# A change to a kernel

A Trainium2 kernel in raw Bass. Each change is traced through the code before it is run; then its result is given, and at the end why.

## The inputs

From the reference program:

~~~python
kernel_name = 'mk_vit_tower_d2_tok_img1024_r4_205bd2'
~~~

The reference program's inputs, by name, type and shape:

~~~text
x: float32 [16, 3, 96, 96]
L0_tok_W_lin: float32 [256, 768]
L0_tok_b_lin: float32 [256]
L0_tok_class_token: float32 [1, 1, 256]
L0_tok_position_embeddings: float32 [1, 37, 256]
L0_attn_Wq: float32 [256, 256]
L0_attn_Wk: float32 [256, 256]
L0_attn_Wv: float32 [256, 256]
L0_attn_Wo: float32 [256, 256]
L0_ffn_w_freq_real: float32 [256, 256]
L0_ffn_w_freq_imag: float32 [256, 256]
L0_ffn_bias: float32 [256]
L1_attn_in_proj_w: float32 [1024, 256]
L1_attn_conv_w: float32 [512, 64, 4]
L1_attn_conv_b: float32 [512]
L1_attn_ln_g: float32 [512]
L1_attn_ln_b: float32 [512]
L1_attn_fc_w: float32 [256, 512]
L1_attn_fc_b: float32 [256]
L1_attn_cproj_w: float32 [512, 256]
L1_attn_cproj_b: float32 [512]
L1_attn_out_w: float32 [256, 512]
L1_ffn_Wr: float32 [256, 16]
L1_ffn_br: float32 [16]
L1_ffn_W1: float32 [16, 256, 1024]
L1_ffn_b1: float32 [16, 1024]
L1_ffn_W2: float32 [16, 1024, 256]
L1_ffn_b2: float32 [16, 256]
~~~

## The kernel

This version passes the check below. Parts that the changes do not touch are left out, as marked.

~~~python
import numpy as np
import concourse.bass as bass
from concourse import mybir
from contextlib import ExitStack
F32 = mybir.dt.float32
BF16 = mybir.dt.bfloat16
I32 = mybir.dt.int32
ALU = mybir.AluOpType
ACT = mybir.ActivationFunctionType
AX = mybir.AxisListType
P = 128
IMAGES = 16
SEQ = 37
TOKENS = IMAGES * SEQ
HALF = TOKENS // 2
D = 256
DB = D // P
PATCH = 768
PB = PATCH // P
HEADS = 16
HD = D // HEADS
HPB = HEADS // DB
INNER = 512
IB = INNER // P
TAPS = 4
PADSEQ = SEQ + TAPS - 1
EPS = 1e-5
EXPERTS = 16
HIDDEN = 1024
HB = HIDDEN // P
PAIRS = 2 * TOKENS
TILES = EXPERTS + (PAIRS - EXPERTS) // P
AHEAD = 2
SLOTS = (TILES + AHEAD + 1) * P
ROWS = [P, P, P, P, TOKENS - 4 * P]
RT = len(ROWS)
LIMITS = (TOKENS - 1) // P + 1
WCOLS = DB * HIDDEN + HB * D + HB
RING = 4
ATT = [(h * HALF + o, n) for h in range(2) for o, n in ((0, 111), (111, 111), (222, 74))]
UNITS = [(t, b) for t in range(len(ATT)) for b in range(4)]
AW = 111
PAIRW = 3 * HD
CONST = {}
def _columns():
    at = 0
    for name, n in (("cos", SEQ), ("sin", SEQ), ("headmask", HPB), ("ident", P), ("means", P), ("ones", P),
                    ("tri", P), ("attmask", AW), ("tri16", EXPERTS + 1), ("slots16", RT * EXPERTS),
                    ("limits", LIMITS), ("iota16", EXPERTS)):
        CONST[name] = (at, n)
        at += n
    return at
NCONST = _columns()
VEC = {}
def _vcolumns():
    at = 0
    for name, n in (("ffn_bias", DB), ("conv_b", IB), ("ln_g", IB), ("ln_b", IB), ("fc_b", DB),
                    ("cproj_b", IB)):
        VEC[name] = (at, n)
        at += n
    return at
NVEC = _vcolumns()
def _jobs():
    def each(name, h, blocks):
        return [(name, h, m) for m in range(blocks)]
    v = [("spec_a", part, j) for part in range(2) for j in range(DB)]
    v += [("mean", 0, 0), ("mean", 0, 1)] + [("spec_m", d) for d in range(DB)]
    v += [(x, h, m, r) for h in range(2) for m in range(DB) for x in ("q", "k") for r in range(2)]
    v += [("fc_bias",)] + [("score", u) for u in range(len(UNITS))]
    v += each("wo", 0, DB) + [("mean", 1, 0)] + each("ffn", 0, DB)
    v += [("wo", 1, 0), ("mean", 2, 0), ("wo", 1, 1), ("mean", 1, 1)] + each("inh", 0, IB)
    v += each("ffn", 1, DB) + [("mean", 2, 1)] + each("inh", 1, IB)
    v += each("conv", 0, IB) + [("conv", 1, 0), ("mean", 3, 0)] + each("conv", 1, IB)[1:]
    v += each("fc", 0, DB) + [("mean", 3, 1)] + each("cproj", 0, IB)
    v += [("fc", 1, 0)] + each("out", 0, DB) + [("fc", 1, 1), ("mean", 4, 0)]
    v += each("cproj", 1, IB) + each("out", 1, DB) + [("mean", 4, 1)]
    v += [("logits",), ("count",), ("slots",), ("starts",), ("gt", 0), ("gt", 1)]
    v += [("b2", t) for t in range(RT)]
    a = each("tok", 0, DB) + each("tok", 1, DB) + [("var", 0, 0), ("var", 0, 1)]
    a += [("v", t) for t in range(len(ATT))]
    a += [("pt", u) for u in range(len(UNITS))]
    a += [("var", 1, 0), ("var", 2, 0), ("var", 1, 1)] + each("gate", 0, IB)
    a += [("var", 2, 1)] + each("gate", 1, IB) + [("var", 3, 0), ("var", 3, 1), ("var", 4, 0)]
    a += [("hrow", t) for t in range(RT - 1)] + [("var", 4, 1), ("hrow", RT - 1)]
    a += [("xrow", t) for t in range(RT)]
    return v, a
NORMS = [(0, 0), (0, 1), (1, 0), (2, 0), (1, 1), (2, 1), (3, 0), (3, 1), (4, 0), (4, 1)]
NORMALISED = [(0, 0), (0, 1), (2, 0), (2, 1), (4, 0), (4, 1)]
VJOBS, AJOBS = _jobs()
VNUM = {k: n for n, k in enumerate(VJOBS)}
ANUM = {k: n for n, k in enumerate(AJOBS)}
VBANKS = ABANKS = 3
def vit_tower_kernel(nc, patches, spec_w, spec_c, tok_w, tok_add, tok_sel, attn_w, consts, vecs,
                     inproj_w, conv_w, fc_w, cproj_w, out_w, router_w, router_b, experts, b2,
                     out):
    ctx = ExitStack()
    with ctx:
        def sb(name, shape, dt=F32):
            return ctx.enter_context(nc.sbuf_tensor(name, shape, dt))
        def sem(name):
            return ctx.enter_context(nc.semaphore(name))
        slot_rows = nc.dram_tensor("slot_rows", [SLOTS, D], F32).ap()
        cst = sb("cst", [P, NCONST])
        vec = sb("vec", [P, NVEC])
# ... lines 105 to 108 left out
        parts, at = [], 0
# ... lines 110 to 112 left out
        tokw, inw, convw, fcw, cprojw = parts
# ... lines 114 to 120 left out
        routerw = sb("routerw", [P, DB, EXPERTS])
        routerb = sb("routerb", [1, EXPERTS])
# ... lines 123 to 126 left out
        sc = patchm[0:AW, 0:8 * AW].rearrange("p (x n) -> p x n", x=2)
        pr = patchm[0:AW, 8 * AW:24 * AW].rearrange("p (x n) -> p x n", x=4)
        prT = patchm[0:AW, 24 * AW:32 * AW].rearrange("p (x n) -> p x n", x=2)
        res = patchm[:, 0:IB * TOKENS].rearrange("p (k n) -> p k n", k=IB)
        base = patchm[:, 0:RT * D].rearrange("p (t c) -> p t c", t=RT)
        xrow = patchm[:, RT * D:2 * RT * D].rearrange("p (t c) -> p t c", t=RT)
        vals = spec[0:AW, 0:len(ATT) * HEADS // 2 * PAIRW].rearrange("p (t a n) -> p t a n", t=len(ATT), n=PAIRW)
        gate = spec[:, 0:IB * TOKENS].rearrange("p (k n) -> p k n", k=IB)
        got = spec[:, 0:RT * D].rearrange("p (t c) -> p t c", t=RT)
        got2 = spec[:, RT * D:2 * RT * D].rearrange("p (t c) -> p t c", t=RT)
        keym = sb("keym", [P, 2 * IB * HALF])
        sq = keym[:, :].rearrange("p (h k n) -> p h k n", h=2, k=IB)
        kheads = wexp[:, 1:4, :].rearrange("p u c -> p (u c)")[:, 0:HEADS * TOKENS].rearrange(
            "p (m e n) -> p m e n", m=DB, e=HPB)
        hid = keym[:, 0:HB * P].rearrange("p (m n) -> p m n", m=HB)
        hpad = attnm[:, 0:IB * IMAGES * PADSEQ].rearrange("p (k i s) -> p k i s", k=IB, i=IMAGES)
        hT = sb("hT", [P, DB, TOKENS])
        xn = sb("xn", [P, DB, TOKENS])
        fcs = xn
        cen = sb("cen", [P, IB, TOKENS])
        qT = cen[:, 0:2, :]
        oT = cen[:, 2:4, :]
        std = sb("std", [P, 2, HALF])
        rstd = sb("rstd", [P, 2, HALF])
        fcb = sb("fcb", [P, DB])
        eps = sb("eps", [P, 1])
        spa = sb("spa", [P, 2, DB, D])
        specm = sb("specm", [P, DB, D])
        kr = sb("kr", [P, DB, HALF])
        rot1 = sb("rot1", [P, HALF])
        rot2 = sb("rot2", [P, HALF])
        identb = sb("identb", [P, P], BF16)
        maskb = sb("maskb", [AW, 4, AW], BF16)
        trib = sb("trib", [P, P], BF16)
# ... lines 161 to 164 left out
        psums = sb("psums", [AW, 2, 4])
        rden = sb("rden", [AW, 2, 4])
        prob = sb("prob", [P, RT, EXPERTS])
        rtmp = sb("rtmp", [P, RT, EXPERTS])
        pick = sb("pick", [P, 2, RT, EXPERTS])
        both = sb("both", [P, RT, EXPERTS], BF16)
        ptmp = sb("ptmp", [P, 2, RT, EXPERTS])
        gates = sb("gates", [P, RT, EXPERTS])
        slotv = sb("slotv", [P, RT, EXPERTS])
        red = sb("red", [P, 5, RT])
# ... lines 175 to 181 left out
        zeros = ysb[:, :]
        def c(name, rows=P):
            at, n = CONST[name]
            return cst[0:rows, at:at + n]
        def vcol(name, m):
            at, _ = VEC[name]
            return vec[:, at + m:at + m + 1]
        bank = [ctx.enter_context(nc.psum_tensor(f"bank{i}", [P, 512], F32)) for i in range(8)]
        vbank, abank, obank = bank[0:3], bank[3:6], bank[6:8]
        xs_bank, up_bank_a, up_bank_b, y_bank = bank[2], bank[3], bank[0], bank[6]
        def vb(key):
            return vbank[VNUM[key] % VBANKS]
        def ab(key):
            return abank[ANUM[key] % ABANKS]
        const_in, spec_in, tok_in, attn_in, rest_in = (
            sem(n) for n in ("const_in", "spec_in", "tok_in", "attn_in", "rest_in"))
        v_full, v_read = sem("v_full"), sem("v_read")
        a_full, a_read = sem("a_full"), sem("a_read")
        squared = sem("squared")
        xn_ready = sem("xn_ready")
# ... lines 202 to 206 left out
        zeros_ready = sem("zeros_ready")
        bf16_consts = sem("bf16_consts")
        q_ready = sem("q_ready")
        probs_ready = sem("probs_ready")
        sums_ready = sem("sums_ready")
        probs_normal = sem("probs_normal")
        pv_done = sem("pv_done")
        o_ready = sem("o_ready")
        dve_step = sem("dve_step")
        fc_folded = sem("fc_folded")
        fc_divided = sem("fc_divided")
        fc_ready = sem("fc_ready")
        shifted = sem("shifted")
        exped = sem("exped")
        picked = sem("picked")
        slots_ready = sem("slots_ready")
        scattered = sem("scattered")
        w_in = [sem(f"w_in{i}") for i in range(RING)]
        xs_first = [sem(f"xs_first{i}") for i in range(AHEAD)]
# ... lines 226 to 238 left out
        def tiles_of(eng, e):
            return (eng.value_load(starts[0:1, bass.ds(e, 1)], min_val=0, max_val=TILES - 1),
                    eng.value_load(starts[0:1, bass.ds(e + 1, 1)], min_val=1, max_val=TILES))
# ... lines 242 to 272 left out
            def expert(e, u, following):
                first, end = tiles_of(sp, e)
                with sp.Fori(first, end) as j:
                    sp.wait_ge(xs_turned, j + (AHEAD + 1))
                    sp.dma_start(xs[:, AHEAD, :], slot_rows[bass.ds((j + (AHEAD + 1)) * P, P), :]).then_inc(xs_in, 16)
                    sp.wait_ge(y_ready, j + 1)
                    sp.dma_start(slot_rows[bass.ds(j * P, P), :], ysb[:, :]).then_inc(y_out, 16)
                if following is not None:
                    sp.dma_start(wexp[:, u, :], experts[bass.ds(following, 1)].rearrange("o p c -> (o p) c")
                                 ).then_inc(w_in[u], 16)
                return end
# ... lines 284 to 333 left out
        def _(pe):
            order = {"v": 0, "a": 0}
            def fill(key):
                if key in VNUM:
                    n = VNUM[key]
                    assert n == order["v"], (key, n, order)
                    order["v"] += 1
                    if n >= VBANKS:
                        pe.wait_ge(v_read, n - VBANKS + 1)
                    return vb(key)
                n = ANUM[key]
                assert n == order["a"], (key, n, order)
                order["a"] += 1
                if n >= ABANKS:
                    pe.wait_ge(a_read, n - ABANKS + 1)
                return ab(key)
            def linear(key, dst, lhs, rhs, more=None):
                pairs = list(zip(lhs, rhs)) + (more or [])
                for k, (l, r) in enumerate(pairs):
                    mm = nc.tensor.matmul(dst, l, r, start=k == 0, stop=k == len(pairs) - 1)
                mm.then_inc(v_full if key in VNUM else a_full, 1)
            def cols(h):
                return slice(h * HALF, (h + 1) * HALF)
            ident, means = c("ident"), c("means")
            def mean(n, h, src, blocks):
                linear(("mean", n, h), fill(("mean", n, h))[:, 0:HALF], [means] * blocks,
                       [src[:, k, cols(h)] for k in range(blocks)])
            def var(n, h, blocks):
                b = fill(("var", n, h))
                pe.wait_ge(squared, NORMS.index((n, h)) + 1)
                linear(("var", n, h), b[:, 0:HALF], [means] * blocks, [sq[:, h, k, :] for k in range(blocks)])
            def read_out(*key):
                if key in VNUM:
                    pe.wait_ge(v_read, VNUM[key] + 1)
                else:
                    pe.wait_ge(a_read, ANUM[key] + 1)
            def dense(name, h, blocks, w, src, depth, first=0):
                for m in blocks:
                    linear((name, h, m), fill((name, h, m))[:, 0:HALF],
                           [w[:, k, first + m * P:first + (m + 1) * P] for k in range(depth)],
                           [src[:, k, cols(h)] for k in range(depth)])
# ... lines 375 to 385 left out
            def spec_m(d):
                b = fill(("spec_m", d))
                ds = slice(d * P, (d + 1) * P)
                linear(("spec_m", d), b[:, 0:D],
                       [spa[:, part, k, ds] for part in range(2) for k in range(DB)],
                       [f[:, k, :] for f in (co, ns) for k in range(DB)])
            pe.wait_ge(tok_in, 64)
            def tok(h, m):
                b = fill(("tok", h, m))
                ms = slice(m * P, (m + 1) * P)
                linear(("tok", h, m), b[:, 0:HALF], [tokw[:, k, ms] for k in range(PB)],
                       [xpatch[:, k, cols(h)] for k in range(PB)],
                       [(tokadd[:, ms], toksel[:, :])])
# ... lines 399 to 413 left out
            for h in range(2):
                pe.wait_ge(xn_ready, h + 1)
                for m in range(DB):
                    ms = slice(m * P, (m + 1) * P)
# ... lines 418 to 424 left out
                    c0, n = ATT[t]
                    linear(("v", t), fill(("v", t))[0:n, 0:D], [xn[:, k, c0:c0 + n] for k in range(DB)],
                           [attnw[:, 4, k, :] for k in range(DB)])
            pe.wait_ge(rest_in, 9 * 16)
            b = fill(("fc_bias",))
            for m in range(DB):
                for k in range(IB):
                    mm = nc.tensor.matmul(b[:, m:m + 1], fcw[:, k, m * P:(m + 1) * P], vcol("ln_b", k),
                                          start=k == 0, stop=k == IB - 1)
            mm.then_inc(v_full, 1)
            pe.wait_ge(bf16_consts, 2)
            for u in range(len(UNITS) + 4):
                if u < len(UNITS):
                    t, four = UNITS[u]
                    c0, n = ATT[t]
                    if four == 0 and t in (0, 3):
                        pe.wait_ge(k_split, 2 + 2 * (t // 3))
                        pe.wait_ge(q_ready, 2 + 2 * (t // 3))
                    b = fill(("score", u))
# ... lines 444 to 446 left out
                    nc.tensor.matmul(b[0:n, 0:4 * n].rearrange("p (a q) -> p a q", a=4), qT[:, m, c0:c0 + n],
                                     kheads[:, m, e:e + 4, c0:c0 + n],
                                     start=False, stop=True).then_inc(v_full, 1)
                if 0 <= u - 3 < len(UNITS):
                    w = u - 3
# ... lines 452 to 454 left out
                    for a in range(4):
                        mm = nc.tensor.transpose(b[0:n, a * n:(a + 1) * n], pr[0:n, w % 4, a * n:(a + 1) * n],
                                                 ident[0:n, 0:n])
                    mm.then_inc(a_full, 1)
                if 0 <= u - 4 < len(UNITS):
                    w = u - 4
                    t, four = UNITS[w]
                    n = ATT[t][1]
                    pe.wait_ge(a_read, ANUM["pt", w] + 1)
                    if four == 0 and t >= 2:
                        pe.wait_ge(o_ready, t - 1)
# ... lines 466 to 500 left out
            dense("inh", 1, range(IB), inw, cen, DB)
            pe.wait_ge(xn_ready, NORMALISED.index((2, 1)) + 1)
            dense("gate", 1, range(IB), inw, xn, DB, INNER)
            def conv(h, m):
                read_out("inh", h, m)
                linear(("conv", h, m), fill(("conv", h, m))[:, 0:HALF].rearrange("p (i s) -> p i s", s=SEQ),
                       [convw[:, m, tap, :] for tap in range(TAPS)],
                       [hpad[:, m, 8 * h:8 * h + 8, tap:tap + SEQ] for tap in range(TAPS)])
# ... lines 509 to 523 left out
            var(3, 1, IB)
            dense("cproj", 0, [3], cprojw, fcs, DB)
            dense("fc", 1, [0], fcw, cen, IB)
            read_out("cproj", 0, 3)
            dense("out", 0, range(DB), outw, cen, IB)
            dense("fc", 1, [1], fcw, cen, IB)
            read_out("out", 0, 1)
            mean(4, 0, hT, DB)
            pe.wait_ge(fc_ready, 2 * DB)
            dense("cproj", 1, [0, 1], cprojw, fcs, DB)
            var(4, 0, DB)
            dense("cproj", 1, [2, 3], cprojw, fcs, DB)
            def rows(name, src, t):
                b = fill((name, t))
                for m in range(DB):
                    mm = nc.tensor.transpose(b[0:ROWS[t], m * P:(m + 1) * P],
                                             src[:, m, t * P:t * P + ROWS[t]], ident)
                mm.then_inc(a_full, 1)
            read_out("cproj", 1, 3)
            rows("hrow", hT, 0)
            dense("out", 1, range(DB), outw, cen, IB)
            rows("hrow", hT, 1)
            read_out("out", 1, 1)
            mean(4, 1, hT, DB)
            rows("hrow", hT, 2)
            rows("hrow", hT, 3)
            var(4, 1, DB)
            rows("hrow", hT, 4)
            rows("xrow", xn, 0)
            rows("xrow", xn, 1)
            b = fill(("logits",))
            for t in range(RT):
                if t == HALF // P:
                    pe.wait_ge(xn_ready, len(NORMALISED))
                ts = slice(t * P, t * P + ROWS[t])
                es = slice(t * EXPERTS, (t + 1) * EXPERTS)
                if ROWS[t] < P:
                    nc.tensor.matmul(b[:, es], c("ones", 1), routerb[:, :], start=True, stop=True)
                nc.tensor.matmul(b[0:ROWS[t], es], c("ones", 1)[:, 0:ROWS[t]], routerb[:, :], start=True, stop=False)
                for k in range(DB):
                    mm = nc.tensor.matmul(b[0:ROWS[t], es], xn[:, k, ts], routerw[:, k, :],
                                          start=False, stop=k == DB - 1)
            mm.then_inc(v_full, 1)
            for t in range(2, RT):
                rows("xrow", xn, t)
            pe.wait_ge(picked, 1)
            b = fill(("count",))
            for t in range(RT):
                mm = nc.tensor.matmul(b[0:EXPERTS, 0:1], both[0:ROWS[t], t, :], onesb[0:ROWS[t], 0:1],
                                      start=t == 0, stop=t == RT - 1)
            mm.then_inc(v_full, 1)
            b = fill(("slots",))[:, 0:RT * EXPERTS]
            nc.tensor.matmul(b, trib[:, :], both[:, :, :].rearrange("p t e -> p (t e)"), start=True, stop=False)
            for t in range(RT - 1):
# ... lines 578 to 581 left out
            for k in range(LIMITS):
                mm = nc.tensor.matmul(b, over[:, k, :], slots16b[:, :], start=False, stop=k == LIMITS - 1)
            mm.then_inc(v_full, 1)
            linear(("starts",), fill(("starts",))[:, 0:EXPERTS + 1], [over[:, k, :] for k in range(LIMITS)],
                   [tri16b[:, :]] * LIMITS)
            pe.wait_ge(picked, 3)
            for g in range(2):
                b = fill(("gt", g))
                for t in ((0, 1, 2, 3), (4,))[g]:
                    mm = nc.tensor.transpose(b[0:EXPERTS, (t % 4) * P:(t % 4 + 1) * P], gates[:, t, :], ident)
                mm.then_inc(v_full, 1)
            for t in range(RT):
                b = fill(("b2", t))
                pe.wait_ge(v_read, VNUM["gt", t // 4] + 1)
                linear(("b2", t), b[0:ROWS[t], 0:D], [gT[:, t * P:t * P + ROWS[t]]], [b2s[:, :]])
            pe.wait_ge(v_read, len(VJOBS))
            pe.wait_ge(a_read, len(AJOBS))
            def turn(rows, j):
                for k in range(DB):
                    mm = nc.tensor.transpose(xs_bank[:, k * P:(k + 1) * P], rows[:, k * P:(k + 1) * P], ident)
                mm.then_inc(xs_turned, 1)
            for j in range(AHEAD):
                pe.wait_ge(xs_first[j], 16)
# ... lines 605 to 608 left out
            with pe.Fori(0, EXPERTS // RING) as g:
                for u in range(RING):
# ... lines 611 to 613 left out
                    with pe.Fori(first, end) as j:
                        pe.wait_ge(w_in[u], g * 16 + 16)
                        pe.wait_ge(xs_copied, j + 1)
                        for up_bank, full, m0 in ((up_bank_a, up_a, 0), (up_bank_b, up_b, 4)):
                            for i in range(4):
                                m = m0 + i
                                for k in range(DB):
                                    mm = nc.tensor.matmul(
                                        up_bank[:, i * P:(i + 1) * P], w1[:, k, m * P:(m + 1) * P],
                                        xsT[:, bass.ds(j, 1), k, :].rearrange("p j n -> p (j n)"),
                                        start=k == 0, stop=k == DB - 1)
                            mm.then_inc(full, 1)
                        pe.wait_ge(xs_in, j * 16 + 16)
                        pe.wait_ge(xs_copied, j + AHEAD)
                        turn(xs[:, AHEAD, :], j)
                        pe.wait_ge(relu_a, j + 1)
                        for m in range(HB):
                            if m == HB // 2:
                                pe.wait_ge(relu_b, j + 1)
                            mm = nc.tensor.matmul(y_bank[:, 0:D], hid[:, m, :], w2[:, m, :],
                                                  start=m == 0, stop=m == HB - 1)
                        mm.then_inc(down, 1)
        @block.scalar
        def _(act):
            def take(key):
                act.wait_ge(a_full, ANUM[key] + 1)
                return ab(key)
            def cols(h):
                return slice(h * HALF, (h + 1) * HALF)
            def square(n, h, blocks):
                act.wait_ge(v_read, VNUM["mean", n, h] + 1)
                nc.scalar.activation(sq[:, h, 0:blocks, :], cen[:, 0:blocks, cols(h)], ACT.Square
                                     ).then_inc(squared, 1)
            def deviation(n, h, blocks):
                nc.scalar.activation(std[:, h, :], take(("var", n, h))[:, 0:HALF], ACT.Sqrt, bias=eps[:, :],
                                     scale=D / (blocks * P)).then_inc(a_read, 1)
            def gates_of(h):
                for m in range(IB):
                    nc.scalar.activation(gate[:, m, cols(h)], take(("gate", h, m))[:, 0:HALF], ACT.Silu
                                         ).then_inc(a_read, 1)
            def fc_of(h):
                for m in range(DB):
                    act.wait_ge(fc_divided, DB * h + m + 1)
                    nc.scalar.activation(fcs[:, m, cols(h)], (rot1, rot2)[m][:, :], ACT.Silu,
                                         bias=fcb[:, m:m + 1]).then_inc(fc_ready, 1)
            def rows(name, dst, t):
                nc.scalar.activation(dst[0:ROWS[t], t, :], take((name, t))[0:ROWS[t], 0:D], ACT.Copy
                                     ).then_inc(a_read, 1)
            for h in range(2):
                for m in range(DB):
                    b = take(("tok", h, m))
                    nc.scalar.activation(hT[:, m, cols(h)], b[:, 0:HALF], ACT.Copy).then_inc(a_read, 1)
            act.wait_ge(eps_ready, 1)
            square(0, 0, DB)
            deviation(0, 0, DB)
            square(0, 1, DB)
            deviation(0, 1, DB)
            act.wait_ge(const_in, 16)
            def split_keys(h, m, heads):
                act.wait_ge(k_rotated, 2 * h + m + 1)
                for e in heads:
                    kk = nc.scalar.activation(kheads[:, m, e, cols(h)], kr[:, m, :], ACT.Copy,
                                              scale=c("headmask")[:, e:e + 1])
                if e == HPB - 1:
                    kk.then_inc(k_split, 1)
            for m in range(DB):
                split_keys(0, m, range(HPB))
            act.wait_ge(vals_zero, 1)
            for t, (c0, n) in enumerate(ATT):
                b = take(("v", t))
                values = b[0:n, 0:D].rearrange("p (a x d) -> p a x d", x=2, d=HD)
                nc.scalar.activation(vals[0:n, t, :, 0:HD], values[:, :, 0, :], ACT.Copy)
                nc.scalar.activation(vals[0:n, t, :, 2 * HD:3 * HD], values[:, :, 1, :], ACT.Copy).then_inc(a_read, 1)
            for u in range(len(UNITS) + 4):
                if u < len(UNITS):
                    n = ATT[UNITS[u][0]][1]
                    act.wait_ge(v_read, VNUM["score", u] + 1)
                    if u >= 4:
                        act.wait_ge(a_full, ANUM["pt", u - 4] + 1)
                    nc.scalar.activation(pr[0:n, u % 4, 0:4 * n], sc[0:n, u % 2, 0:4 * n], ACT.Exp,
                                         scale=HD ** -0.5).then_inc(probs_ready, 1)
                if 0 <= u - 3 < len(UNITS):
                    w = u - 3
                    n = ATT[UNITS[w][0]][1]
                    b = take(("pt", w))
                    if w >= 2:
                        act.wait_ge(pv_done, w - 1)
                    nc.scalar.activation(prT[0:n, w % 2, 0:4 * n], b[0:n, 0:4 * n], ACT.Copy).then_inc(a_read, 1)
                if u < DB * HPB // 2:
                    split_keys(1, 2 * u // HPB, range(2 * u % HPB, 2 * u % HPB + 2))
                if 0 <= u - 4 < len(UNITS) and UNITS[u - 4][1] == 3:
                    t = UNITS[u - 4][0]
                    c0, n = ATT[t]
                    act.wait_ge(pv_done, u - 3)
                    nc.scalar.activation(oT[:, :, c0:c0 + n],
                                         obank[t % 2][:, 0:2 * n].rearrange("p (m n) -> p m n", m=2),
                                         ACT.Copy).then_inc(o_ready, 1)
                if u == len(UNITS) + 1:
                    square(1, 0, DB)
# ... lines 713 to 720 left out
            deviation(2, 1, DB)
            gates_of(1)
            square(3, 0, IB)
            deviation(3, 0, IB)
            fc_of(0)
            square(3, 1, IB)
            deviation(3, 1, IB)
            fc_of(1)
            square(4, 0, DB)
            deviation(4, 0, DB)
            for t in range(RT - 1):
                rows("hrow", base, t)
                if t == 1:
                    square(4, 1, DB)
            deviation(4, 1, DB)
            rows("hrow", base, RT - 1)
            for t in range(RT):
                rows("xrow", xrow, t)
            act.wait_ge(shifted, 1)
            nc.scalar.activation(rtmp[:, :, :], prob[:, :, :], ACT.Exp).then_inc(exped, 1)
            act.wait_ge(slots_ready, 2)
            with act.Fori(0, EXPERTS // RING) as g:
                for u in range(RING):
                    b1 = wexp[:, u, WCOLS - HB:WCOLS]
                    first, end = tiles_of(act, g * RING + u)
                    with act.Fori(first, end) as j:
                        act.wait_ge(up_a, j + 1)
                        for i in range(4):
                            r = nc.scalar.activation(hid[:, i, :], up_bank_a[:, i * P:(i + 1) * P], ACT.Relu,
                                                     bias=b1[:, i:i + 1])
                        r.then_inc(relu_a, 1)
                        act.wait_ge(down, j + 1)
                        act.wait_ge(y_out, j * 16 + 16)
                        nc.scalar.activation(ysb[:, :], y_bank[:, 0:D], ACT.Copy).then_inc(y_ready, 1)
        @block.vector
        def _(dve):
            steps = [0]
            def then(ins):
                steps[0] += 1
                ins.then_inc(dve_step, 1)
                dve.wait_ge(dve_step, steps[0])
            def take(key):
                dve.wait_ge(v_full, VNUM[key] + 1)
                return vb(key)
            def cols(h):
                return slice(h * HALF, (h + 1) * HALF)
            def centre(n, h, x, blocks):
                b = take(("mean", n, h))
                nc.vector.scalar_tensor_tensor(
                    out=cen[:, 0:blocks, cols(h)], in0=b[:, 0:HALF].unsqueeze(1).to_broadcast([P, blocks, HALF]),
                    scalar=-D / (blocks * P), in1=x[:, :, cols(h)], op0=ALU.mult, op1=ALU.add).then_inc(v_read, 1)
            def inverse(n, h):
                dve.wait_ge(a_read, ANUM["var", n, h] + 1)
                then(nc.vector.reciprocal(rstd[:, h, :], std[:, h, :]))
            def normalise(n, h):
                nc.vector.tensor_tensor(xn[:, :, cols(h)], cen[:, 0:DB, cols(h)],
                                        rstd[:, h, :].unsqueeze(1).to_broadcast([P, DB, HALF]), ALU.mult
                                        ).then_inc(xn_ready, 1)
# ... lines 779 to 786 left out
            for part in range(2):
                for j in range(DB):
                    b = take(("spec_a", part, j))
                    nc.vector.tensor_copy(spa[:, part, j, :], b[:, 0:D]).then_inc(v_read, 1)
            centre(0, 0, hT, DB)
            centre(0, 1, hT, DB)
            for d in range(DB):
                b = take(("spec_m", d))
                nc.vector.tensor_scalar(specm[:, d, :], b[:, 0:D], 1.0 / D, None, ALU.mult).then_inc(v_read, 1)
                inverse(0, d)
                normalise(0, d)
            for h in range(2):
                for m in range(DB):
                    for x in ("q", "k"):
# ... lines 801 to 804 left out
                        for r, (tmp, table) in enumerate(((rot1, "cos"), (rot2, "sin"))):
                            b = take((x, h, m, r))
                            nc.vector.tensor_tensor(
                                tmp[:, :].rearrange("p (i s) -> p i s", s=SEQ),
                                b[:, 0:HALF].rearrange("p (i s) -> p i s", s=SEQ),
                                c(table).unsqueeze(1).to_broadcast([P, 8, SEQ]), ALU.mult).then_inc(v_read, 1)
                        dve.wait_ge(v_read, VNUM[x, h, m, 1] + 1)
                        if x == "q":
                            nc.vector.tensor_tensor(qT[:, m, cols(h)], rot1[:, :], rot2[:, :], ALU.add
                                                    ).then_inc(q_ready, 1)
                        else:
                            if h:
                                dve.wait_ge(k_split, m + 1)
                            nc.vector.tensor_tensor(kr[:, m, :], rot1[:, :], rot2[:, :], ALU.add
                                                    ).then_inc(k_rotated, 1)
            dve.wait_ge(rest_in, 9 * 16)
            at, _ = VEC["fc_b"]
            nc.vector.tensor_tensor(fcb[:, :], take(("fc_bias",))[:, 0:DB], vec[:, at:at + DB], ALU.add
                                    ).then_inc(v_read, 1)
            for u in range(len(UNITS) + 1):
                if u < len(UNITS):
                    n = ATT[UNITS[u][0]][1]
                    b = take(("score", u))
                    s4 = b[0:n, 0:4 * n].rearrange("p (a q) -> p a q", a=4)
                    then(nc.vector.tensor_reduce(smax[0:n, u % 3, :], s4, AX.X, ALU.max))
                    if u >= 2:
                        dve.wait_ge(probs_ready, u - 1)
                    nc.vector.tensor_tensor(sc[0:n, u % 2, 0:4 * n].rearrange("p (a q) -> p a q", a=4), s4,
                                            smax[0:n, u % 3, :].unsqueeze(2).to_broadcast([n, 4, n]), ALU.subtract
                                            ).then_inc(v_read, 1)
                if u >= 1:
                    w = u - 1
                    n = ATT[UNITS[w][0]][1]
                    dve.wait_ge(probs_ready, w + 1)
                    then(nc.vector.tensor_reduce(
                        psums[0:n, w % 2, :], pr[0:n, w % 4, 0:4 * n].rearrange("p (a q) -> p a q", a=4), AX.X, ALU.add))
                    if w >= 2:
                        dve.wait_ge(probs_normal, w - 1)
                    nc.vector.reciprocal(rden[0:n, w % 2, :], psums[0:n, w % 2, :]).then_inc(sums_ready, 1)
            def add_to_stream(name, h, m):
                b = take((name, h, m))
                nc.vector.tensor_tensor(hT[:, m, cols(h)], b[:, 0:HALF], hT[:, m, cols(h)], ALU.add
                                        ).then_inc(v_read, 1)
            def ffn(h):
                for m in range(DB):
                    b = take(("ffn", h, m))
                    divided = (rot1, rot2)[m]
                    then(nc.vector.tensor_tensor(divided[:, :], b[:, 0:HALF], rstd[:, h, :], ALU.mult))
                    nc.vector.scalar_tensor_tensor(
                        out=hT[:, m, cols(h)], in0=divided[:, :], scalar=vcol("ffn_bias", m),
                        in1=hT[:, m, cols(h)], op0=ALU.add, op1=ALU.add).then_inc(v_read, 1)
            def inh(h):
                for m in range(IB):
                    b = take(("inh", h, m))
                    nc.vector.tensor_tensor(hpad[:, m, 8 * h:8 * h + 8, TAPS - 1:PADSEQ],
                                            b[:, 0:HALF].rearrange("p (i s) -> p i s", s=SEQ),
                                            rstd[:, h, :].rearrange("p (i s) -> p i s", s=SEQ), ALU.mult
                                            ).then_inc(v_read, 1)
            def conv(h, m):
                b = take(("conv", h, m))
                dve.wait_ge(a_read, ANUM["gate", h, m] + 1)
                nc.vector.scalar_tensor_tensor(out=res[:, m, cols(h)], in0=b[:, 0:HALF], scalar=vcol("conv_b", m),
                                               in1=gate[:, m, cols(h)], op0=ALU.add, op1=ALU.mult
                                               ).then_inc(v_read, 1)
            def fc(h, m):
                b = take(("fc", h, m))
                if h:
                    dve.wait_ge(fc_ready, m + 1)
                nc.vector.tensor_tensor((rot1, rot2)[m][:, :], b[:, 0:HALF], rstd[:, h, :], ALU.mult
                                        ).then_inc(fc_divided, 1)
                dve.wait_ge(fc_divided, DB * h + m + 1)
                dve.sem_inc(v_read, 1)
            def cproj(h):
                for m in range(IB):
                    b = take(("cproj", h, m))
                    nc.vector.scalar_tensor_tensor(out=cen[:, m, cols(h)], in0=b[:, 0:HALF], scalar=vcol("cproj_b", m),
                                                   in1=res[:, m, cols(h)], op0=ALU.add, op1=ALU.add
                                                   ).then_inc(v_read, 1)
# ... lines 883 to 910 left out
            fc(0, 1)
            centre(3, 1, res, IB)
            cproj(0)
            inverse(3, 1)
            fc(1, 0)
            add_to_stream("out", 0, 0)
            add_to_stream("out", 0, 1)
            fc(1, 1)
            centre(4, 0, hT, DB)
            inverse(4, 0)
            normalise(4, 0)
            cproj(1)
            add_to_stream("out", 1, 0)
            add_to_stream("out", 1, 1)
            centre(4, 1, hT, DB)
            inverse(4, 1)
            normalise(4, 1)
            wide = [P, RT, EXPERTS]
            def each(x):
                return x.unsqueeze(2).to_broadcast(wide)
            def over_tiles(x):
                return x.unsqueeze(1).to_broadcast(wide)
            tmp, iota = rtmp[:, :, :], over_tiles(c("iota16"))
            logits = take(("logits",))[:, 0:RT * EXPERTS].rearrange("p (t e) -> p t e", e=EXPERTS)
            src = logits
            for k in range(2):
                then(nc.vector.tensor_reduce(red[:, k, :], src, AX.X, ALU.max))
                then(nc.vector.tensor_tensor(slotv[:, :, :], src, each(red[:, k, :]), ALU.is_equal))
                then(nc.vector.tensor_tensor(slotv[:, :, :], slotv[:, :, :], iota, ALU.mult))
                then(nc.vector.tensor_reduce(red[:, 2 + k, :], slotv[:, :, :], AX.X, ALU.min))
                then(nc.vector.tensor_tensor(pick[:, k, :, :], iota, each(red[:, 2 + k, :]), ALU.is_equal))
                if k == 0:
                    then(nc.vector.scalar_tensor_tensor(out=tmp, in0=pick[:, 0, :, :], scalar=-1e30, in1=logits,
                                                        op0=ALU.mult, op1=ALU.add))
                    src = tmp
            nc.vector.tensor_tensor(both[:, :, :], pick[:, 0, :, :], pick[:, 1, :, :], ALU.add).then_inc(picked, 1)
            then(nc.vector.tensor_tensor(prob[:, :, :], logits, each(red[:, 0, :]), ALU.subtract))
            dve.sem_inc(shifted, 1)
            dve.sem_inc(v_read, 1)
            b = take(("count",))
            then(nc.vector.tensor_tensor(
                over[:, :, :], b[0:EXPERTS, 0:1].unsqueeze(2).to_broadcast([EXPERTS, LIMITS, P]),
                c("limits", EXPERTS).unsqueeze(2).to_broadcast([EXPERTS, LIMITS, P]), ALU.is_gt))
            dve.sem_inc(picked, 1)
            dve.sem_inc(v_read, 1)
            b = take(("slots",))
            both_choices = [P, 2, RT * EXPERTS]
            then(nc.vector.tensor_tensor(ptmp[:, :, :, :].rearrange("p k t e -> p k (t e)"),
# ... lines 959 to 961 left out
            with nc.allow_low_precision(reason="one whole number below 4096 and zeros"):
                nc.vector.tensor_reduce(slot[:, :, :], ptmp[:, :, :, :], AX.X, ALU.add).then_inc(slots_ready, 1)
            b = take(("starts",))
            then(nc.vector.tensor_copy(starts[:, :], b[0:1, 0:EXPERTS + 1]))
# ... lines 966 to 972 left out
            then(nc.vector.tensor_tensor(ptmp[:, :, :, :].rearrange("p k t e -> p k (t e)"),
                                         pick[:, :, :, :].rearrange("p k t e -> p k (t e)"),
                                         prob[:, :, :].rearrange("p t e -> p (t e)").unsqueeze(1)
                                         .to_broadcast(both_choices), ALU.mult))
            nc.vector.tensor_tensor(gates[:, :, :], ptmp[:, 0, :, :], ptmp[:, 1, :, :], ALU.add).then_inc(picked, 1)
            nc.vector.tensor_reduce(gsel[:, :, :], ptmp[:, :, :, :], AX.X, ALU.add)
            for g, n in ((0, 4 * P), (1, ROWS[4])):
                b = take(("gt", g))
                nc.vector.tensor_copy(gT[:, 4 * P * g:4 * P * g + n], b[0:EXPERTS, 0:n]).then_inc(v_read, 1)
            for t in range(RT):
                b = take(("b2", t))
                dve.wait_ge(a_read, ANUM["hrow", t] + 1)
                rows = base[0:ROWS[t], t, :]
                nc.vector.tensor_tensor(rows, b[0:ROWS[t], 0:D], rows, ALU.add).then_inc(v_read, 1)
            def copy_rows(tile):
                nc.vector.tensor_copy(xsT[:, bass.ds(tile, 1), :, :].rearrange("p j k n -> p (j k) n"),
                                      xs_bank[:, 0:D].rearrange("p (k n) -> p k n", k=DB)).then_inc(xs_copied, 1)
# ... lines 990 to 1014 left out
def _constants():
# ... lines 1016 to 1039 left out
    block["slots16"] = np.tile(P * tri16[:, 0:EXPERTS], (1, RT))
    block["limits"] = np.tile(np.array([-1] + [P * k for k in range(1, LIMITS)]), (P, 1))
    block["iota16"] = np.tile(e - EXPERTS, (P, 1))
    consts = np.zeros((P, NCONST), np.float32)
    for name, (at, n) in CONST.items():
# ... lines 1045 to 1051 left out
def _blocks(w):
    return w.reshape(-1, P, w.shape[1]).transpose(1, 0, 2)
def kernel(**inputs):
# ... lines 1055 to 1095 left out
    for name, a in args.items():
        a = _np.ascontiguousarray(a)
        arrays[f"in_{name}"] = a
        aps.append(nc.dram_tensor(f"in_{name}", a.shape, _mybir.dt.from_np(a.dtype), kind="ExternalInput").ap())
    out = nc.dram_tensor("out_0", (TOKENS, D), _mybir.dt.float32, kind="ExternalOutput").ap()
# ... lines 1101 to 1104 left out
~~~

## The check

Each version is built for the chip and then run in the instruction-level simulator with its race detector on. The run must end, and the outputs must be finite and agree with the reference within bounds. A version can fail by a data race, a semaphore race, a deadlock, NaN or inf, wrong values, a read of memory that it has not written, or a refusal by the build. The simulator fills memory that was never written with NaN and refuses most reads of bytes that still belong to an earlier tile. The race detector takes semaphore waits and drains, with what follows from them, as order. Queue order serves between TensorE's matmuls and transposes, except in the row-tile case below; on another engine it does not order a compute instruction's write after an earlier compute instruction's read, whatever the distance. It also counts as data races, when nothing orders them, two engines on one PSUM bank and 32-partition quadrant, reads included; two matmuls from different row tiles of one tiling mode into one bank and quadrant; and two Pool instructions in which different Q7 cores both read or both write the same 16 partitions, the cores being counted from each operand's start partition. A wait on an engine's compute instruction covers its earlier compute instructions. Most reads of SBUF or PSUM bytes last written under another tensor's name are refused, padding included.

## Change 1, to the kernel above

~~~diff
--- before.py
+++ after.py
@@ -80,12 +80,12 @@
     a += [("v", t) for t in range(len(ATT))]
     a += [("pt", u) for u in range(len(UNITS))]
     a += [("var", 1, 0), ("var", 2, 0), ("var", 1, 1)] + each("gate", 0, IB)
-    a += [("var", 2, 1)] + each("gate", 1, IB) + [("var", 3, 0), ("var", 3, 1), ("var", 4, 0)]
-    a += [("hrow", t) for t in range(RT - 1)] + [("var", 4, 1), ("hrow", RT - 1)]
-    a += [("xrow", t) for t in range(RT)]
+    a += [("var", 2, 1)] + each("gate", 1, IB) + [("var", 3, 0), ("var", 3, 1)]
+    a += [("hrow", 0), ("hrow", 1), ("rowvar",)] + [("xrow", t) for t in range(RT)]
+    a += [("hrow", t) for t in range(2, RT)]
     return v, a
 NORMS = [(0, 0), (0, 1), (1, 0), (2, 0), (1, 1), (2, 1), (3, 0), (3, 1), (4, 0), (4, 1)]
-NORMALISED = [(0, 0), (0, 1), (2, 0), (2, 1), (4, 0), (4, 1)]
+NORMALISED = [(0, 0), (0, 1), (2, 0), (2, 1)]
 VJOBS, AJOBS = _jobs()
 VNUM = {k: n for n, k in enumerate(VJOBS)}
 ANUM = {k: n for n, k in enumerate(AJOBS)}
@@ -135,6 +135,7 @@
         got = spec[:, 0:RT * D].rearrange("p (t c) -> p t c", t=RT)
         got2 = spec[:, RT * D:2 * RT * D].rearrange("p (t c) -> p t c", t=RT)
         keym = sb("keym", [P, 2 * IB * HALF])
+        sqlast = keym[:, 0:DB * TOKENS].rearrange("p (k n) -> p k n", k=DB)
         sq = keym[:, :].rearrange("p (h k n) -> p h k n", h=2, k=IB)
         kheads = wexp[:, 1:4, :].rearrange("p u c -> p (u c)")[:, 0:HEADS * TOKENS].rearrange(
             "p (m e n) -> p m e n", m=DB, e=HPB)
@@ -148,6 +149,8 @@
         oT = cen[:, 2:4, :]
         std = sb("std", [P, 2, HALF])
         rstd = sb("rstd", [P, 2, HALF])
+        rowrstd = sb("rowrstd", [P, 2, RT])
+        rbias = sb("rbias", [P, EXPERTS])
         fcb = sb("fcb", [P, DB])
         eps = sb("eps", [P, 1])
         spa = sb("spa", [P, 2, DB, D])
@@ -213,6 +216,7 @@
         pv_done = sem("pv_done")
         o_ready = sem("o_ready")
         dve_step = sem("dve_step")
+        rows_divide = sem("rows_divide")
         fc_folded = sem("fc_folded")
         fc_divided = sem("fc_divided")
         fc_ready = sem("fc_ready")
@@ -431,7 +435,8 @@
                 for k in range(IB):
                     mm = nc.tensor.matmul(b[:, m:m + 1], fcw[:, k, m * P:(m + 1) * P], vcol("ln_b", k),
                                           start=k == 0, stop=k == IB - 1)
-            mm.then_inc(v_full, 1)
+            nc.tensor.matmul(b[:, DB:DB + EXPERTS], c("ones", 1), routerb[:, :], start=True, stop=True
+                             ).then_inc(v_full, 1)
             pe.wait_ge(bf16_consts, 2)
             for u in range(len(UNITS) + 4):
                 if u < len(UNITS):
@@ -530,9 +535,7 @@
             read_out("out", 0, 1)
             mean(4, 0, hT, DB)
             pe.wait_ge(fc_ready, 2 * DB)
-            dense("cproj", 1, [0, 1], cprojw, fcs, DB)
-            var(4, 0, DB)
-            dense("cproj", 1, [2, 3], cprojw, fcs, DB)
+            dense("cproj", 1, range(IB), cprojw, fcs, DB)
             def rows(name, src, t):
                 b = fill((name, t))
                 for m in range(DB):
@@ -543,29 +546,44 @@
             rows("hrow", hT, 0)
             dense("out", 1, range(DB), outw, cen, IB)
             rows("hrow", hT, 1)
-            read_out("out", 1, 1)
-            mean(4, 1, hT, DB)
-            rows("hrow", hT, 2)
-            rows("hrow", hT, 3)
-            var(4, 1, DB)
-            rows("hrow", hT, 4)
-            rows("xrow", xn, 0)
-            rows("xrow", xn, 1)
-            b = fill(("logits",))
-            for t in range(RT):
-                if t == HALF // P:
-                    pe.wait_ge(xn_ready, len(NORMALISED))
-                ts = slice(t * P, t * P + ROWS[t])
+            last_mean = fill(("mean", 4, 1))
+            logits, rowvar = fill(("logits",)), fill(("rowvar",))
+            def router(t):
                 es = slice(t * EXPERTS, (t + 1) * EXPERTS)
                 if ROWS[t] < P:
-                    nc.tensor.matmul(b[:, es], c("ones", 1), routerb[:, :], start=True, stop=True)
-                nc.tensor.matmul(b[0:ROWS[t], es], c("ones", 1)[:, 0:ROWS[t]], routerb[:, :], start=True, stop=False)
+                    nc.tensor.matmul(logits[:, es], c("ones", 1), routerb[:, :], start=True, stop=True)
                 for k in range(DB):
-                    mm = nc.tensor.matmul(b[0:ROWS[t], es], xn[:, k, ts], routerw[:, k, :],
-                                          start=False, stop=k == DB - 1)
+                    mm = nc.tensor.matmul(logits[0:ROWS[t], es], cen[:, k, t * P:t * P + ROWS[t]], routerw[:, k, :],
+                                          start=k == 0, stop=k == DB - 1)
+                return mm
+            def variance(t):
+                if ROWS[t] < P:
+                    nc.tensor.matmul(rowvar[:, t:t + 1], means, means[:, 0:1], start=True, stop=True)
+                for k in range(DB):
+                    mm = nc.tensor.matmul(rowvar[0:ROWS[t], t:t + 1], sqlast[:, k, t * P:t * P + ROWS[t]],
+                                          means[:, 0:1], start=k == 0, stop=k == DB - 1)
+                return mm
+            ahead = HALF // P
+            pe.wait_ge(squared, NORMS.index((4, 0)) + 1)
+            for t in range(ahead):
+                router(t)
+                variance(t)
+            read_out("out", 1, 1)
+            linear(("mean", 4, 1), last_mean[:, 0:HALF], [means] * DB, [hT[:, k, cols(1)] for k in range(DB)])
+            for t in range(ahead):
+                rows("xrow", cen, t)
+            read_out("mean", 4, 1)
+            for t in range(ahead, RT):
+                mm = router(t)
             mm.then_inc(v_full, 1)
+            pe.wait_ge(squared, NORMS.index((4, 1)) + 1)
+            for t in range(ahead, RT):
+                mm = variance(t)
+            mm.then_inc(a_full, 1)
+            for t in range(ahead, RT):
+                rows("xrow", cen, t)
             for t in range(2, RT):
-                rows("xrow", xn, t)
+                rows("hrow", hT, t)
             pe.wait_ge(picked, 1)
             b = fill(("count",))
             for t in range(RT):
@@ -642,7 +660,8 @@
                 return slice(h * HALF, (h + 1) * HALF)
             def square(n, h, blocks):
                 act.wait_ge(v_read, VNUM["mean", n, h] + 1)
-                nc.scalar.activation(sq[:, h, 0:blocks, :], cen[:, 0:blocks, cols(h)], ACT.Square
+                dst = sqlast[:, :, cols(h)] if n == 4 else sq[:, h, 0:blocks, :]
+                nc.scalar.activation(dst, cen[:, 0:blocks, cols(h)], ACT.Square
                                      ).then_inc(squared, 1)
             def deviation(n, h, blocks):
                 nc.scalar.activation(std[:, h, :], take(("var", n, h))[:, 0:HALF], ACT.Sqrt, bias=eps[:, :],
@@ -657,8 +676,9 @@
                     nc.scalar.activation(fcs[:, m, cols(h)], (rot1, rot2)[m][:, :], ACT.Silu,
                                          bias=fcb[:, m:m + 1]).then_inc(fc_ready, 1)
             def rows(name, dst, t):
-                nc.scalar.activation(dst[0:ROWS[t], t, :], take((name, t))[0:ROWS[t], 0:D], ACT.Copy
-                                     ).then_inc(a_read, 1)
+                scale = rowrstd[0:ROWS[t], 1, t:t + 1] if name == "xrow" else 1.0
+                nc.scalar.activation(dst[0:ROWS[t], t, :], take((name, t))[0:ROWS[t], 0:D], ACT.Copy,
+                                     scale=scale).then_inc(a_read, 1)
             for h in range(2):
                 for m in range(DB):
                     b = take(("tok", h, m))
@@ -690,8 +710,12 @@
                     act.wait_ge(v_read, VNUM["score", u] + 1)
                     if u >= 4:
                         act.wait_ge(a_full, ANUM["pt", u - 4] + 1)
-                    nc.scalar.activation(pr[0:n, u % 4, 0:4 * n], sc[0:n, u % 2, 0:4 * n], ACT.Exp,
-                                         scale=HD ** -0.5).then_inc(probs_ready, 1)
+                    if u >= 2:
+                        act.wait_ge(sums_ready, u - 1)
+                    for a in range(4):
+                        e = nc.scalar.activation(pr[0:n, u % 4, a * n:(a + 1) * n], sc[0:n, u % 2, a * n:(a + 1) * n],
+                                                 ACT.Exp, scale=HD ** -0.5, accum_out=psums[0:n, u % 2, a:a + 1])
+                    e.then_inc(probs_ready, 1)
                 if 0 <= u - 3 < len(UNITS):
                     w = u - 3
                     n = ATT[UNITS[w][0]][1]
@@ -727,17 +751,18 @@
             deviation(3, 1, IB)
             fc_of(1)
             square(4, 0, DB)
-            deviation(4, 0, DB)
-            for t in range(RT - 1):
-                rows("hrow", base, t)
-                if t == 1:
-                    square(4, 1, DB)
-            deviation(4, 1, DB)
-            rows("hrow", base, RT - 1)
+            rows("hrow", base, 0)
+            rows("hrow", base, 1)
+            square(4, 1, DB)
+            nc.scalar.activation(rowrstd[:, 0, :], take(("rowvar",))[:, 0:RT], ACT.Sqrt, bias=eps[:, :]
+                                 ).then_inc(a_read, 1)
+            act.wait_ge(rows_divide, 1)
             for t in range(RT):
                 rows("xrow", xrow, t)
             act.wait_ge(shifted, 1)
             nc.scalar.activation(rtmp[:, :, :], prob[:, :, :], ACT.Exp).then_inc(exped, 1)
+            for t in range(2, RT):
+                rows("hrow", base, t)
             act.wait_ge(slots_ready, 2)
             with act.Fori(0, EXPERTS // RING) as g:
                 for u in range(RING):
@@ -819,8 +844,9 @@
                                                     ).then_inc(k_rotated, 1)
             dve.wait_ge(rest_in, 9 * 16)
             at, _ = VEC["fc_b"]
-            nc.vector.tensor_tensor(fcb[:, :], take(("fc_bias",))[:, 0:DB], vec[:, at:at + DB], ALU.add
-                                    ).then_inc(v_read, 1)
+            b = take(("fc_bias",))
+            nc.vector.tensor_copy(rbias[:, :], b[:, DB:DB + EXPERTS])
+            nc.vector.tensor_tensor(fcb[:, :], b[:, 0:DB], vec[:, at:at + DB], ALU.add).then_inc(v_read, 1)
             for u in range(len(UNITS) + 1):
                 if u < len(UNITS):
                     n = ATT[UNITS[u][0]][1]
@@ -836,8 +862,6 @@
                     w = u - 1
                     n = ATT[UNITS[w][0]][1]
                     dve.wait_ge(probs_ready, w + 1)
-                    then(nc.vector.tensor_reduce(
-                        psums[0:n, w % 2, :], pr[0:n, w % 4, 0:4 * n].rearrange("p (a q) -> p a q", a=4), AX.X, ALU.add))
                     if w >= 2:
                         dve.wait_ge(probs_normal, w - 1)
                     nc.vector.reciprocal(rden[0:n, w % 2, :], psums[0:n, w % 2, :]).then_inc(sums_ready, 1)
@@ -917,27 +941,32 @@
             add_to_stream("out", 0, 1)
             fc(1, 1)
             centre(4, 0, hT, DB)
-            inverse(4, 0)
-            normalise(4, 0)
             cproj(1)
             add_to_stream("out", 1, 0)
             add_to_stream("out", 1, 1)
             centre(4, 1, hT, DB)
-            inverse(4, 1)
-            normalise(4, 1)
+            dve.wait_ge(a_read, ANUM["rowvar",] + 1)
+            nc.vector.reciprocal(rowrstd[:, 1, :], rowrstd[:, 0, :]).then_inc(rows_divide, 1)
             wide = [P, RT, EXPERTS]
             def each(x):
                 return x.unsqueeze(2).to_broadcast(wide)
             def over_tiles(x):
                 return x.unsqueeze(1).to_broadcast(wide)
             tmp, iota = rtmp[:, :, :], over_tiles(c("iota16"))
-            logits = take(("logits",))[:, 0:RT * EXPERTS].rearrange("p (t e) -> p t e", e=EXPERTS)
+            dve.wait_ge(rows_divide, 1)
+            logits = slotv[:, :, :]
+            then(nc.vector.tensor_tensor(
+                logits, take(("logits",))[:, 0:RT * EXPERTS].rearrange("p (t e) -> p t e", e=EXPERTS),
+                each(rowrstd[:, 1, :]), ALU.mult))
+            dve.sem_inc(v_read, 1)
+            then(nc.vector.tensor_tensor(logits, logits, over_tiles(rbias[:, :]), ALU.add))
+            first = prob[:, :, :]
             src = logits
             for k in range(2):
                 then(nc.vector.tensor_reduce(red[:, k, :], src, AX.X, ALU.max))
-                then(nc.vector.tensor_tensor(slotv[:, :, :], src, each(red[:, k, :]), ALU.is_equal))
-                then(nc.vector.tensor_tensor(slotv[:, :, :], slotv[:, :, :], iota, ALU.mult))
-                then(nc.vector.tensor_reduce(red[:, 2 + k, :], slotv[:, :, :], AX.X, ALU.min))
+                then(nc.vector.tensor_tensor(first, src, each(red[:, k, :]), ALU.is_equal))
+                then(nc.vector.tensor_tensor(first, first, iota, ALU.mult))
+                then(nc.vector.tensor_reduce(red[:, 2 + k, :], first, AX.X, ALU.min))
                 then(nc.vector.tensor_tensor(pick[:, k, :, :], iota, each(red[:, 2 + k, :]), ALU.is_equal))
                 if k == 0:
                     then(nc.vector.scalar_tensor_tensor(out=tmp, in0=pick[:, 0, :, :], scalar=-1e30, in1=logits,
@@ -946,7 +975,6 @@
             nc.vector.tensor_tensor(both[:, :, :], pick[:, 0, :, :], pick[:, 1, :, :], ALU.add).then_inc(picked, 1)
             then(nc.vector.tensor_tensor(prob[:, :, :], logits, each(red[:, 0, :]), ALU.subtract))
             dve.sem_inc(shifted, 1)
-            dve.sem_inc(v_read, 1)
             b = take(("count",))
             then(nc.vector.tensor_tensor(
                 over[:, :, :], b[0:EXPERTS, 0:1].unsqueeze(2).to_broadcast([EXPERTS, LIMITS, P]),
~~~

### Trace

1. The diff, hunk by hunk.
- `_jobs`: `("var", 4, 0)` and `("var", 4, 1)` go, and `("rowvar",)` comes in. The A tail is now hrow 0, hrow 1, rowvar, xrow 0..4, hrow 2..4. `NORMALISED` drops to 4 entries.
- Buffers: `sqlast` is a view of `keym`. `rowrstd` and `rbias` are new SBUF tensors. `rows_divide` is a new semaphore.
- PE fc_bias: an extra K=1 matmul writes columns 2:18 of that bank.
- PE tail: cproj 1 runs unbroken. `router` and `variance` write the banks of logits and rowvar. xrow now comes from `cen`, and hrow 2..4 come last.
- ACT: `square` writes `sqlast` for n == 4. `rows` gains a scale. Exp is split in four with `accum_out` into `psums`. The tail is reordered.
- DVE: copy into `rbias`, no sum reduce, reciprocal of `rowrstd`. Logits are built in `slotv`, with `prob` as scratch.

2. Job numbers. A: tok 0-3, var 4-5, v 6-11, pt 12-35, var 36-38, gate 39-42, var 43, gate 44-47, var(3,0) 48, var(3,1) 49, hrow 0 = 50, hrow 1 = 51, rowvar = 52, xrow 0..4 = 53..57, hrow 2..4 = 58..60. V: out 1 = 94, 95; mean(4,1) = 96; logits = 97; count = 98. PE calls `fill` in that order on both lists, so the `assert` lines hold.

3. fc_bias. `c("ones", 1)` is [1, 128] and `routerb` is [1, 16], giving [128, 16] in columns 2:18, within 512. Its `start=True` clears written-bits over the bank, but both earlier column groups are finished and nothing adds to them later. The increment moves to this last matmul. DVE reads both ranges after `take(("fc_bias",))`. The load of `routerb` is in the left-out lines, and `rest_in` is waited to 9*16 just before.

4. Exp with sums. For u = 0 and 1, the slots `psums[.., 0]` and `psums[.., 1]` are fresh. For u = 2, `act.wait_ge(sums_ready, 1)` covers the reciprocal of w = 0, which read slot 0. For u = 23, `sums_ready >= 22` covers w = 21. Could this cycle? The reciprocal w = u-2 needs `probs_ready >= u-1`, an earlier ACT trip, and scores up to u-1. The left-out Pool loop supplies `probs_normal`, whose wait here concerns only w-2. No cycle shows. DVE's read of `psums` follows `probs_ready >= w+1`, incremented on the fourth Exp. `sc` reuse is still guarded by `probs_ready`.

5. `sqlast` bytes. It spans `keym` columns 0:1184, exactly the h = 0 half of `sq`. The last reader of that half is var(3,0), and ACT passed `take(("var", 3, 0))` in `deviation(3, 0)`. square(4,0) writes 0:296 and 592:888, square(4,1) writes 296:592 and 888:1184. Early variance (t = 0, 1) reads 0:256 and 592:848, disjoint from square(4,1). Tile 2 reads 256:384, after `squared` >= 10. These bytes are ordered.

6. Early router. `ahead` = 296 // 128 = 2. The wait `squared >= 9` follows ACT's wait on mean(4,0)'s `v_read`, hence centre(4,0), so `cen` columns 0:256 are final. cproj(1) writes only columns 296 and up. Banks: mean(4,1) takes 96 % 3 = 0, logits 97 % 3 = 1, while out(1,1), still perhaps being read by DVE, is 95 % 3 = 2. `fill(("logits",))` waited `v_read >= 95`, so out(1,0) in bank 1 has been read. No conflict there.

7. rowvar bank. 52 % 3 = 1, so `bank[4]`. Its fill waits `a_read >= 50`, so var(3,1), the previous user of bank 1, has been read. Partial tile 4 is preceded by a full 128-row matmul, which gives every partition of column 4 a finite value. The intended contents are fine.

8. Does the count on `a_full` match the job numbers? PE's increments in program order after hrow 1, which brings `a_full` to 52:
- `for t in range(ahead): rows("xrow", cen, t)`: each ends in `mm.then_inc(a_full, 1)`. The value becomes 53, then 54.
- `for t in range(ahead, RT): mm = variance(t)` then `mm.then_inc(a_full, 1)`. The value becomes 55.

So rowvar, job 52, is filled first but signalled third. The fills of xrow 0 and 1 need `a_read >= 51` and `>= 52`, that is hrow 0 and hrow 1 read by ACT. ACT does `rows("hrow", base, 0)` and `rows("hrow", base, 1)` before square(4,1), so nothing holds xrow 0 and 1 back until rowvar.

9. What ACT waits for. After `square(4, 1, DB)` comes `take(("rowvar",))`, which is `act.wait_ge(a_full, 53)`. That is met by xrow 0's transpose. square(4,1) itself waits `v_read >= 97`, from centre(4,1). At that moment PE has finished the early variances and can be no further than `pe.wait_ge(squared, 10)`, because ACT raises `squared` to 10 on that very square.

Could some other wait of ACT cover `variance(2..4)`? Those matmuls follow `squared >= 10`, and ACT has between square(4,1) and the Sqrt only the `a_full >= 53` wait. None covers them. So ACT's Sqrt reads `rowvar[:, 0:5]` in `bank[4]`, all four quadrants, while PE writes columns 2, 3 and 4 of the same bank. No edge leads from those writes to that read, and none from the read to those writes: PE's next `a_read` wait is in the fill of xrow 2, after the variances.

10. Kind of failure. The overlap is both a read against unordered writes at the same bytes and two engines in one PSUM bank and quadrant. The Trainium skill's page on PSUM calls the latter a `PSUM_COLLISION`, with colliding reads returning wrong data. The columns are not virgin memory: var(3,1) filled columns 0:296 of that bank under the same tensor. A stale read would therefore be finite garbage in tiles 2..4, behind the race. The increments on `a_full` all come from PE in one order, so this is not two rival increments; the wait simply names too low a count.

11. Remaining places. xrow 0 waits 54, met by xrow 1; xrow 1 waits 55, met by rowvar's increment; both are late enough. xrow 2 onward counts correctly again. Fill of hrow 4 needs `a_read >= 58`, xrow 4 read, which needs `rows_divide`, which needs rowvar's `a_read`. No cycle. The DVE chain through `slotv` and `prob` is stepped by `then`, and `rowrstd` is waited via `rows_divide`. ACT's later hrow reads precede DVE's `a_read` waits in the b2 loop. Pool's waits on xrow are left out.

12. Weighing. The one fault found is the early pass of `take(("rowvar",))`. It follows from program order on every schedule, since the racing writes sit behind the square that ACT issues immediately before its read. No earlier failure was found in the attention or bias changes. The forecast is a data race on the rowvar bank between ACT's Sqrt and PE's late variance matmuls.

Verdict before the run: it fails with a data race (chance of passing: 3 in 100).

### Result

The version failed with a data race.

~~~text
PsumBankConflict: PSUM bank conflict (core 0): PE WRITE(bank4) and the earlier Activation READ(bank4) both use PSUM bank 4, partitions 0-31, and nothing orders them: the earlier instruction is Activation instruction #207 and engine PE is only synchronized with Activation instructions through #206.
Prior Instruction I-2296 : ACT Activation wait:S[a_full]>=53 out=[dt.float32@rowrstd_set:[[10, 128], [1, 5]]] in=[dt.float32@bank4_set:[[512, 128], [1, 5]], dt.float32@eps_set:[[1, 128], [1, 1]], 1, 0] func=ActivationFunctionType.Sqrt  update:S[a_read]++1
Current Instruction I-1470 :  PE Matmult wait:S[squared]>=10 out=[dt.float32@bank4_set+2:[[512, 128], [1, 1]]] in=[dt.float32@cst_set+210:[[823, 128], [1, 1]], dt.float32@keym_set+256:[[2368, 128], [1, 128]]] start_tensor_calc=True stop_tensor_calc=False tile_size=(128, 128) tile_position=(0, 0) 
~~~

## Trying a fix

Steps 8 and 9 found this: Activation #207 is the Sqrt with `a_full>=53`, and the PE write is tile 2's first late variance matmul, `bank4_set+2`. The repair must make the Sqrt wait for 55, rowvar's own increment; the job numbers and PE's early transposes can stay.

~~~diff
--- before.py
+++ after.py
@@ -755,5 +755,6 @@
             rows("hrow", base, 1)
             square(4, 1, DB)
-            nc.scalar.activation(rowrstd[:, 0, :], take(("rowvar",))[:, 0:RT], ACT.Sqrt, bias=eps[:, :]
+            act.wait_ge(a_full, ANUM["xrow", 1] + 1)
+            nc.scalar.activation(rowrstd[:, 0, :], ab(("rowvar",))[:, 0:RT], ACT.Sqrt, bias=eps[:, :]
                                  ).then_inc(a_read, 1)
             act.wait_ge(rows_divide, 1)
~~~

ANUM of xrow 1 is 54, so the wait is for 55, reached only by the last variance matmul. PE needs `a_read` 51 and 52 for xrow 0 and 1, both given before the Sqrt, and `squared` 10 from the preceding square, so no cycle arises. The fill of xrow 2 then waits for `a_read` 53 before reusing the bank. What remains is a later fault that the race hid, perhaps in left-out Pool or slot lines; that risk looks small. Chance of passing: 88 in 100.

The patched version passed the check.

The run confirms the count. With the Sqrt held until `a_full` is 55, the check passes and no second fault shows; the patched version was not run on a chip. The patch cures the fault: 55 is rowvar's own increment, so it adds no order beyond what the read needs. It gives up no part of the change, and the early transposes stay.

## Why change 1 failed

The rule that decides the case: a count on a shared semaphore names a job only while increments come in job order, and two engines on one PSUM bank and quadrant need order between them. Before the change, in the printed lines, each A job was signalled before the next was filled, so number plus one was right.

A chip could be harmed too. The Trainium skill's PSUM page says the hardware does not arbitrate such a collision and colliding reads mostly get wrong data. Even without overlap, the Sqrt could read columns 2 to 4 before they are written (not run).

The trace in hindsight. The forecast was right. Steps 8 and 9 decided it, and the message agrees with what they traced. The recounts hold: rowvar 52, mean(4,1) 96, logits 97, and fill waits 50, 51, 52 and 95.

Step 3 rests on the left-out load of `routerb`, step 4 on the left-out `probs_normal` side, and step 11 on the left-out Pool waits. The patched version keeps those changes and passes, which settles these doubts for the check only. What the stale finite values of step 10 do to the outputs was not run.

To carry over. When jobs share one counting semaphore and the wait is the job's number plus one, compare the order of the increments, not only of the fills, with the job list. Do so for any job filled early and signalled late.
